# A change to a kernel

A Trainium2 kernel in raw Bass. Each change is traced through the code before it is run; then its result is given, and at the end why.

## The inputs

From the reference program:

~~~python
kernel_name = 'mk_cond_resid_d2_seqx_r8_5a005d'
~~~

The reference program's inputs, by name, type and shape:

~~~text
x: float32 [16, 128, 256]
cond_2048: float32 [16, 256]
L0_cond_W_ih: float32 [256, 768]
L0_cond_W_hh: float32 [256, 768]
L0_cond_b_ih: float32 [768]
L0_cond_b_hh: float32 [768]
L1_cond_ada_w: float32 [256, 1536]
L1_cond_ada_b: float32 [1536]
L1_cond_qkv_w: float32 [256, 6144]
L1_cond_qkv_b: float32 [6144]
L1_cond_out_w: float32 [2048, 256]
L1_cond_out_b: float32 [256]
L1_cond_ffn_w1: float32 [256, 1024]
L1_cond_ffn_b1: float32 [1024]
L1_cond_ffn_w2: float32 [1024, 256]
L1_cond_ffn_b2: float32 [256]
~~~

## The kernel

This version passes the check below. Parts that the changes do not touch are left out, as marked.

~~~python
import concourse.bass as bass
from concourse import mybir
from contextlib import ExitStack
import math
P = 128
B, T, D = 16, 128, 256
KD = D // P
GATES = 3 * D
GM = GATES // P
H, DH = 16, 128
INNER = H * DH
MLP = 4 * D
FM = MLP // P
ADA = 6 * D // P
QUAD = 4
NG = B // QUAD
N = QUAD * T
BS = 8
NBL = T // BS
GB = KD * B
assert BS * B == P
EPS = 1e-6
SCALE = DH ** -0.5
WCOLS = (3 * INNER * KD + H * D + KD * MLP + FM * D)
PB = 4
PC = WCOLS // (NBL * PB)
assert PC * PB * NBL == WCOLS
# ... lines 28 to 36 stand in the diff
AHEAD_PIECES = -(-2 * NA * KD * DH // PC)
LAG = 3
TILES = NG * FM
HALF = N // 2
ROWS_AT, BACK_AT = 13, 17
FORWARD, BACK, HIGH = {5: 0, 6: 1}, {10: 0, 11: 1}, {12: 0, 13: 1}
ROW_TILES = {2: (0, 0), 3: (0, 1), 4: (1, 0), 5: (1, 1)}
# ... lines 44 to 49 stand in the diff
B1 = BO + KD
B2 = B1 + FM
NB = B2 + KD
SH1, SC1, G1, SH2, SC2, G2 = (i * KD for i in range(6))
def build(nc, x, cols_in, gate_rows, W_ih, W_hh, ada_a, ada_r, ada_b, weights, out):
# ... lines 55 to 57 left out
    with ctx:
        def sb(name, shape, dt=f32, scope=ctx):
            return scope.enter_context(nc.sbuf_tensor(name, shape, dt))
# ... lines 61 to 70 left out
        xr = sb("xr", [P, KD, NBL, B * BS])
        y_hi = sb("y_hi", [P, KD, B, T], f16)
        y_lo = sb("y_lo", [P, KD, B, T], f16)
        qk_hi = sb("qk_hi", [P, NA, 2, B, T], f16)
        qk_lo = sb("qk_lo", [P, NA, 2, B, T], f16)
# ... lines 76 to 92 left out
        x32 = sb("x32", [P, 4, KD, P], f32, gru)
        xb_hi = sb("xb_hi", [P, 2, KD, P], f16, gru)
        xb_lo = sb("xb_lo", [P, 2, KD, P], f16, gru)
        hs = sb("hs", [P, 2, BS, GB, 2], f32, gru)
# ... lines 97 to 114 left out
        part = sb("part", [P, 3, QUAD])
# ... lines 116 to 120 left out
        nat0 = sb("nat0", [P, QUAD, D])
        xn = sb("xn", [P, QUAD, D])
        yf = sb("yf", [P, QUAD, KD, T])
        qT_hi = sb("qT_hi", [P, N], f16)
        qT_lo = sb("qT_lo", [P, N], f16)
        kT_hi = sb("kT_hi", [P, N], f16)
        kT_lo = sb("kT_lo", [P, N], f16)
        v_hi = sb("v_hi", [P, 3, N], f16)
        v_lo = sb("v_lo", [P, 3, N], f16)
        pT_hi = sb("pT_hi", [P, QUAD, T], f16)
        pT_lo = sb("pT_lo", [P, QUAD, T], f16)
        aT_hi = sb("aT_hi", [P, 2, N], f16)
        aT_lo = sb("aT_lo", [P, 2, N], f16)
        prob = sb("prob", [P, QUAD, T])
        p_hi = sb("p_hi", [P, N], f16)
        p_lo = sb("p_lo", [P, N], f16)
        mx = sb("mx", [P, QUAD])
        nmx = sb("nmx", [P, QUAD])
# ... lines 139 to 150 stand in the diff
        condR = small[:, NB + GB:NB + GB + GB * BS].rearrange("p (k r) -> p k r", k=KD)
        AT_O = KD * 3 * INNER
        AT_1 = AT_O + H * D
        AT_2 = AT_1 + KD * MLP
        wq_hi, wq_lo = (w[:, 0:AT_O].rearrange("p (n k c) -> p n k c", k=KD, c=DH) for w in (w_hi, w_lo))
# ... lines 156 to 170 left out
        (r_mm, hn_mm, z_mm, r_ok, z_ok, n_ok, npre_ok, u_ok, hhi_ok, h32_ok, hlo_ok) = sems(
            "r_mm hn_mm z_mm r_ok z_ok n_ok npre_ok u_ok hhi_ok h32_ok hlo_ok")
        xt_hi, xt_lo, xp_lo, qk_mm, qk_h, qk_l = sems("xt_hi xt_lo xp_lo qk_mm qk_h qk_l")
        xr_ok, lb_T, lb_st, lb_ag, lb_ve, lb_r, lb_a, lb_b, lb_B, lb_hi, lb_lo = sems(
# ... lines 175 to 185 left out
        halves = (slice(0, GATES // 2), slice(GATES // 2, GATES))
        r_bank, z_bank, n_bank = (bank[0], bank[3]), (bank[1], bank[6]), (bank[2], bank[7])
        r_cols, z_cols = ([ps[:, 0:BS * GB].rearrange("p (t j) -> p t j", t=BS) for ps in pair]
                          for pair in (r_bank, z_bank))
        n_cols = [ps[:, :].rearrange("p (t j s) -> p t j s", t=BS, s=2) for ps in n_bank]
# ... lines 191 to 199 stand in the diff
            return bank[4 if t == 2 else t % 2]
        def by_block(ap):
            return ap.rearrange("p j (n t) -> p j n t", t=BS)
        @block.sync
        def _(sp):
            def load_x(n):
                sp.dma_start(x32[:, n % 4, :, :], x[n, :, :, :]).then_inc(x_in[n % 4], 16)
            def load_pieces(r):
                sp.dma_start(stage[:, r % 2, :], weights[:, r * PB * PC:(r + 1) * PB * PC]).then_inc(stage_in[r % 2], 16)
            sp.dma_start(grow[:, :], gate_rows).then_inc(grow_in, 16)
            load_x(0)
            sp.dma_start(small[:, :], cols_in).then_inc(small_in, 16)
            sp.wait_ge(whh_in[0], 16)
            load_x(1)
            sp.wait_ge(whh_in[1], 16)
            sp.dma_start(adaw[:, :, :], ada_a).then_inc(adaw_in, 16)
            sp.dma_start(adab[:, :], ada_b[0:2 * D].unsqueeze(0).broadcast_to([P, 2 * D])).then_inc(adaw_in, 16)
            load_pieces(0)
            load_x(2)
            for r in range(NBL - 1):
                if r > 0:
                    sp.wait_ge(piece_lo, r * PB)
# ... lines 222 to 228 stand in the diff
                    sp.wait_ge(whh_l, 2 * KD)
                    sp.dma_start(adar, ada_r).then_inc(rest_in, 16)
            def turn(d):
                for half_ok, src, dst in ((p_h, p_hi, pT_hi), (p_l, p_lo, pT_lo)):
                    sp.wait_ge(half_ok, d + 1)
                    if d > 0:
                        sp.wait_ge(a_mm, d)
                    sp.dma_start_transpose(dst[:, :, :], src[:, :]).then_inc(p_turn, 16)
            for d in range(HEADS):
                turn(d)
            for g in range(NG - 1):
                sp.wait_ge(f_out, g * QUAD + QUAD)
                quad = slice(g * QUAD, (g + 1) * QUAD)
                sp.dma_start(out[:, :, quad, :], xr2[:, :, quad, :]).then_inc(y_out, 16)
            for j in range(QUAD):
                sp.wait_ge(f_out, (NG - 1) * QUAD + j + 1)
                b = (NG - 1) * QUAD + j
                sp.dma_start(out[:, :, b, :], xr2[:, :, b, :]).then_inc(y_out, 16)
            sp.wait_ge(y_out, 16 * (NG - 1 + QUAD))
        @block.gpsimd
        def _(pool):
# ... lines 250 to 256 left out
            add, sub, gtt = ALU.add, ALU.subtract, nc.gpsimd.tensor_tensor
            gtt(sel[:, :], ident[0:GK, 0:2 * GM], ident[0:GK, 32:32 + 2 * GM], add).then_inc(sel_ok, 1)
            pool.wait_ge(sel_ok, 1)
            gtt(selrz[:, :], sel[:, 0:4], sel[:, GM:GM + 4], add).then_inc(selrz_ok, 1)
# ... lines 261 to 265 left out
            nc.gpsimd.tensor_copy(pick[:, 0:2 * GB].rearrange("p (m b) -> p m b", b=B),
                                  selrz[:, :].unsqueeze(2).broadcast_to([GK, 4, B])).then_inc(pick_ok, 1)
# ... lines 268 to 276 left out
            def x_low(n):
                pool.wait_ge(xt_hi, n + 1)
                gtt(xb_lo[:, n % 2, :, :], x32[:, n % 4, :, :], xb_hi[:, n % 2, :, :], sub).then_inc(xp_lo, 1)
# ... lines 280 to 293 left out
            pool.wait_ge(lb_lo, NBL)
# ... lines 295 to 299 left out
            def norm_low(g):
                pool.wait_ge(ln_hi, 2 * g + 2)
                quad = slice(g * QUAD, (g + 1) * QUAD)
                gtt(y_lo[:, :, quad, :].rearrange("p k j t -> p j k t"), yf[:, :, :, :],
                    y_hi[:, :, quad, :].rearrange("p k j t -> p j k t"), sub).then_inc(ln_lo, 1)
            def sum_rest(g):
                quad = slice(g * QUAD, (g + 1) * QUAD)
                pool.wait_ge(o_res, KD * (g + 1))
                for k in range(KD):
                    gtt(xr_v[:, k, quad, :, :], xr_v[:, k, quad, :, :],
                        by_block(gb2[:, k, quad].unsqueeze(2).broadcast_to([P, QUAD, T])), add).then_inc(rest_a, 1)
# ... lines 311 to 322 left out
        def _(pe):
            def product(ps, w, a, start, stop):
                mm = nc.tensor.matmul
                mm(ps, w[0], a[0], start=start, stop=False, skip_group_check=True)
                mm(ps, w[1], a[0], start=False, stop=False, skip_group_check=True)
                return mm(ps, w[0], a[1], start=False, stop=stop, skip_group_check=True)
            def x_bias(n):
                for ps, at, width in ((r_bank, 0, GB), (z_bank, GB, GB), (n_bank, 2 * GB, 2 * GB)):
                    nc.tensor.matmul(ps[n % 2][:, 0:BS * width], gpair[:, :],
                                     pick[:, at:at + width].unsqueeze(1).broadcast_to([GK, BS, width]), start=True,
                                     stop=False, skip_group_check=True)
            def gate_cols(n, m):
                c = slice(m % 2 * B, (m % 2 + 1) * B)
                return (r_cols[n % 2][:, :, c], z_cols[n % 2][:, :, c], n_cols[n % 2][:, :, c, 1])[m // 2]
            def x_products(n, order):
                for m, k, i in order:
                    w, a = ((wih_hi, xb_hi), (wih_lo, xb_hi), (wih_hi, xb_lo))[i]
# ... lines 340 to 346 stand in the diff
            def rows_back(n):
                pe.wait_ge(lb_b, n + 1)
                for k in range(KD):
                    mm = nc.tensor.transpose(back_ps[:, k, :], rb[:, k * P:(k + 1) * P], ident[:, :])
                mm.then_inc(lb_B, 1)
            def row_modulation(half, k):
                mm = nc.tensor.matmul(bank[5 - half][:, 0:D], condR[:, k, :],
# ... lines 354 to 356 left out
            def modulation(m):
                for k in range(KD):
                    mm = nc.tensor.matmul(bank[4][:, m * B:(m + 1) * B], adar[:, k, (m - G1) * P:(m - G1 + 1) * P],
                                          condT[:, k, :], start=(k == 0), stop=(k == KD - 1))
                if m == ADA - 1:
# ... lines 362 to 372 left out
            early, middle, last = slice(0, T - 2 * BS), slice(T - 2 * BS, T - BS), slice(T - BS, T)
            def tall_parts(order, which, t):
                n = SLOTS.index((which, WHOLE[0]))
                ps = bank[which][:, :].rearrange("p (j t) -> p j t", j=QUAD)[:, :, t]
                for k, i in order:
                    w, y = ((wq_hi, y_hi), (wq_lo, y_hi), (wq_hi, y_lo))[i]
# ... lines 379 to 398 stand in the diff
                def high(m0, part=slice(None)):
                    for m, k, half in rows[part]:
                        w = slice((m0 + m) * P, (m0 + m + 1) * P)
                        nc.tensor.matmul(out(m0 + m), half[:, k, w], h_hi[:, k * B:(k + 1) * B, 1], start=False,
                                         stop=False, skip_group_check=True)
                def low(m0):
                    for m in range(2):
                        for k in range(KD):
                            mm = nc.tensor.matmul(out(m0 + m), whh_hi[:, k, (m0 + m) * P:(m0 + m + 1) * P],
                                                  h_lo[:, k * B:(k + 1) * B], start=False, stop=k == KD - 1,
                                                  skip_group_check=True)
                    return mm
                def out(m):
                    c = slice(m % 2 * B, (m % 2 + 1) * B)
# ... lines 413 to 416 left out
                high(2, slice(0, 2))
                pe.wait_ge(hlo_ok, t1)
                low(0).then_inc(r_mm, 1)
                low(4).then_inc(hn_mm, 1)
# ... lines 421 to 427 stand in the diff
                    gru_step(r, s)
                    if s == 0 and r > 0:
# ... lines 430 to 432 left out
                    elif s == 5 and r > 0:
                        rows_back(r - 1)
                    if r < NBL - 1:
# ... lines 436 to 438 left out
                                pe.wait_ge(xp_lo, r)
                        elif s == 2 and r == 0:
# ... lines 441 to 482 stand in the diff
                for j in range(QUAD):
                    for k in range(KD):
                        at = (j % 2 * KD + k) * P
                        mm = nc.tensor.transpose(bank[6 + j // 2][:, at:at + P], xr2[:, k, g * QUAD + j, :], ident[:, :])
                    if j % 2:
                        mm.then_inc(ln_T, 1)
            def norm_back(g):
                pe.wait_ge(ln_xn, 2 * g + 2)
                for j in range(QUAD):
                    for k in range(KD):
                        at = (j % 2 * KD + k) * P
                        mm = nc.tensor.transpose(bank[6 + j // 2][:, at:at + P], xn[:, j, k * P:(k + 1) * P], ident[:, :])
                    if j % 2:
                        mm.then_inc(ln_B, 1)
            def pair_rows(g, pair):
# ... lines 498 to 502 left out
                for i in range(2 * KD):
                    mm = nc.tensor.transpose(bank[4][:, i * P:(i + 1) * P], xr2[:, i % KD, g * QUAD + 2 * pair + i // KD, :],
                                             ident[:, :])
                mm.then_inc(ln_T, 1)
            def pair_back(g, pair):
# ... lines 508 to 512 left out
                for i in range(2 * KD):
                    k = i % KD
                    mm = nc.tensor.transpose(bank[4][:, i * P:(i + 1) * P], xn[:, 2 * pair + i // KD, k * P:(k + 1) * P],
                                             ident[:, :])
                mm.then_inc(ln_B, 1)
            def project_out(d):
# ... lines 519 to 525 stand in the diff
                    w = slice(head * D + k * P, head * D + (k + 1) * P)
                    mm = product(bank[6 + k][:, :], (wo_hi[:, w], wo_lo[:, w]), (aT_hi[:, d % 2, :], aT_lo[:, d % 2, :]),
                                 head == 0, head == H - 1)
                if head == H - 1:
                    mm.then_inc(o_mm, 1)
            def tall(d, which, free, ready):
                g, head = d // H, d % H
                pe.wait_ge(free, whole_before(d))
                w = SLOTS.index((which, head))
                for k in range(KD):
                    mm = product(bank[which][:, :], (wq_hi[:, w, k, :], wq_lo[:, w, k, :]),
                                 (y_hi[:, k, g * QUAD:(g + 1) * QUAD, :], y_lo[:, k, g * QUAD:(g + 1) * QUAD, :]),
# ... lines 538 to 543 left out
            def values(d):
# ... lines 545 to 547 left out
                w = SLOTS.index((2, head))
                for j in range(QUAD):
                    for k in range(KD):
                        mm = product(bank[2][:, j * DH:(j + 1) * DH],
                                     (y_hi[:, k, g * QUAD + j, :], y_lo[:, k, g * QUAD + j, :]),
                                     (wq_hi[:, w, k, :], wq_lo[:, w, k, :]), j == 0 and k == 0, k == KD - 1)
                mm.then_inc(v_mm, 1)
            def scores(d):
                g, head = d // H, d % H
                if head not in AHEAD:
# ... lines 558 to 564 stand in the diff
                    c = slice(j * T, (j + 1) * T)
                    if head in AHEAD:
                        e, b = AHEAD.index(head), g * QUAD + j
                        q, k = (tuple(half[:, e, part, b, :] for half in (qk_hi, qk_lo)) for part in range(2))
                    else:
                        q, k = (qT_hi[:, c], qT_lo[:, c]), (kT_hi[:, c], kT_lo[:, c])
                    mm = product(bank[3][:, c], q, k, j == 0, True)
                mm.then_inc(s_mm, 1)
            def attend(d):
# ... lines 574 to 576 left out
                for j in range(QUAD):
                    c = slice(j * T, (j + 1) * T)
# ... lines 579 to 619 left out
            for d in range(HEADS):
# ... lines 621 to 626 left out
                if i in AHEAD:
# ... lines 628 to 630 left out
                if i not in AHEAD:
# ... lines 632 to 636 left out
                if g > 0 and i in BACK:
                    pair_back(g - 1, BACK[i])
                if d == 0:
# ... lines 640 to 647 stand in the diff
                elif (d + 1) % H not in AHEAD:
                    queries(d + 1)
                if late:
# ... lines 651 to 676 left out
        def _(act):
            copy, ident_f = ACT.Copy, ACT.Identity
# ... lines 679 to 681 left out
            def x_high(n):
                act.wait_ge(x_in[n % 4], (n // 4 + 1) * 16)
                nc.scalar.activation(xb_hi[:, n % 2, :, :], x32[:, n % 4, :, :], copy).then_inc(xt_hi, 1)
            def y_high(n):
                act.wait_ge(lb_B, n + 1)
                nc.scalar.activation(y_hi[:, :, :, n * BS:(n + 1) * BS],
                                     back_ps.rearrange("p k (b t) -> p k b t", b=B), copy).then_inc(lb_hi, 1)
            def piece_high(j):
                r, i = j // PB, j % PB
                if i == 0:
# ... lines 692 to 703 stand in the diff
            def gate_high(hi, full, landed, done, k):
                act.wait_ge(landed[k], 16)
                for c in halves:
# ... lines 707 to 712 left out
            for r in range(NBL):
                for s in range(BS):
                    t1 = r * BS + (s + 1)
# ... lines 716 to 724 left out
                    if s == 1 and r < NBL - 2:
                        x_high(r + 2)
                    elif s in (2, 4, 6, 7):
# ... lines 728 to 743 stand in the diff
                b = slice(g * QUAD + 2 * half, g * QUAD + 2 * half + 2)
                nc.scalar.activation(y_hi[:, :, b, :].rearrange("p k j t -> p j k t"), yf[:, two, :, :], copy
                                     ).then_inc(ln_hi, 1)
            def gate_out(g, k, seqs=range(QUAD)):
                act.wait_ge(o_mm, g + 1)
                for j in seqs:
                    b = g * QUAD + j
                    op = nc.scalar.activation(gated[:, k, j, :], bank[6 + k][:, j * T:(j + 1) * T], ident_f,
                                              bias=gbo[:, k, b:b + 1], scale=ada[:, G1 + k, b:b + 1])
                if seqs[-1] == QUAD - 1:
                    op.then_inc(o_gated, 1)
            def norm_copy(g, pair):
                act.wait_ge(ln_T, 2 * g + pair + 1)
                nc.scalar.activation(nat0[:, 2 * pair:2 * pair + 2, :], bank[4][:, :].rearrange("p (j d) -> p j d", j=2),
# ... lines 758 to 763 left out
            def softmax(d):
# ... lines 765 to 767 left out
                for j in range(QUAD):
                    op = nc.scalar.activation(prob[:, j, :], bank[3][:, j * T:(j + 1) * T], ACT.Exp,
                                              bias=nmx[:, j:j + 1], scale=SCALE, accum_out=den[:, j:j + 1])
                op.then_inc(s_exp, 1)
            def query_high(d):
                act.wait_ge(q_mm, whole_before(d) + 1)
                act.wait_ge(s_mm, d)
                nc.scalar.activation(qT_hi[:, :], bank[0][:, :], ident_f,
                                     bias=bT[:, BQ + d % H:BQ + d % H + 1]).then_inc(q_h, 1)
            def key_high(d):
                act.wait_ge(k_mm, whole_before(d) + 1)
                nc.scalar.activation(kT_hi[:, :], bank[1][:, :], ident_f,
                                     bias=bT[:, BQ + H + d % H:BQ + H + d % H + 1]).then_inc(k_h, 1)
            def value_high(d):
                act.wait_ge(v_mm, d + 1)
                nc.scalar.activation(v_hi[:, d % 3, :], bank[2][:, :], copy).then_inc(v_h, 1)
            def attend_high(d):
                act.wait_ge(a_mm, d + 1)
                nc.scalar.activation(aT_hi[:, d % 2, :], bank[5][:, :], ident_f,
                                     bias=bT[:, BV + d % H:BV + d % H + 1]).then_inc(a_h, 1)
            def feed_forward(t, parts=(slice(0, N),)):
# ... lines 789 to 793 left out
                for i, c in enumerate(parts):
                    nc.scalar.activation(hf[:, a, c], up_bank(t)[:, c], ACT.Gelu,
                                         bias=bT[:, B1 + t % FM:B1 + t % FM + 1]).then_inc(f_gelu, 1)
                    act.wait_ge(f_gelu, t + i + 1)
                    nc.scalar.activation(hid_hi[:, a, c], hf[:, a, c], copy).then_inc(f_hi, 1)
            for d in range(HEADS):
                g, i = d // H, d % H
                if i not in AHEAD:
# ... lines 802 to 804 left out
                if i not in AHEAD:
                    key_high(d)
                if g > 0 and i == LAG:
                    gate_out(g - 1, 1)
# ... lines 809 to 816 stand in the diff
                    gate_out(g - 1, 0)
                if g > 0 and i in FORWARD:
                    norm_copy(g - 1, FORWARD[i])
# ... lines 820 to 836 left out
        def _(dve):
            tt, ts, stt = nc.vector.tensor_tensor, nc.vector.tensor_scalar, nc.vector.scalar_tensor_tensor
# ... lines 839 to 849 left out
            tt(gpair[32:GK, :], grow[32:GK, :], ghi[32:GK, :], ALU.subtract).then_inc(gpair_ok, 1)
            def gate_low(lo, full, hi, high, done, k):
                for i, c in enumerate(halves):
                    dve.wait_ge(high, 2 * k + i + 1)
                    tt(lo[:, k, c], full[:, k, c], hi[:, k, c], ALU.subtract).then_inc(done, 1)
            def x_low(n):
                dve.wait_ge(xt_hi, n + 1)
                tt(xb_lo[:, n % 2, :, :], x32[:, n % 4, :, :], xb_hi[:, n % 2, :, :], ALU.subtract).then_inc(xt_lo, 1)
# ... lines 858 to 861 left out
            copy(hs[:, 1, BS - 1, :, 1], cond_row).then_inc(state_ok, 1)
            copy(h_hi[:, :, 1], cond_row).then_inc(hhi_ok, 1)
            dve.wait_ge(state_ok, 1)
            dve.wait_ge(hhi_ok, 1)
# ... lines 866 to 876 stand in the diff
            def rows_var(n):
                dve.wait_ge(lb_st, n + 1)
# ... lines 879 to 881 left out
            def rows_scale(n):
                dve.wait_ge(lb_ag, n + 1)
                dve.wait_ge(rows_ok, 2)
                stt(ra[:, :], row_ps, mvb[:, 0:1], scale_rows[:, :], ALU.subtract, ALU.mult).then_inc(lb_a, 1)
            def rows_shift(n):
                dve.wait_ge(lb_a, n + 1)
                dve.wait_ge(lb_r, n + 1)
                stt(rb[:, :], ra[:, :], rsb[:, :], shift_rows[:, :], ALU.mult, ALU.add).then_inc(lb_b, 1)
            def y_low(n):
                dve.wait_ge(lb_hi, n + 1)
                at = slice(n * BS, (n + 1) * BS)
                tt(y_lo[:, :, :, at], back_ps.rearrange("p k (b t) -> p k b t", b=B), y_hi[:, :, :, at],
                   ALU.subtract).then_inc(lb_lo, 1)
            def row_modulation(half):
                dve.wait_ge(rows_mm, half + 1)
                if half == 0:
                    tt(shift_rows[:, :], bank[5][:, 0:D], adab[:, 0:D], ALU.add).then_inc(rows_ok, 1)
                else:
                    stt(scale_rows[:, :], bank[4][:, 0:D], 1.0, adab[:, D:2 * D], ALU.add, ALU.add
                        ).then_inc(rows_ok, 1)
            def modulation_sums():
                dve.wait_ge(ada_mm, 1)
                tt(ada[:, G1:ADA, :], bank[4][:, G1 * B:ADA * B].rearrange("p (m b) -> p m b", b=B),
                   bT[:, BA + G1:BA + ADA].unsqueeze(2).broadcast_to([P, ADA - G1, B]), ALU.add).then_inc(ada_add, 1)
            def modulation_gates():
                dve.wait_ge(ada_add, 1)
                nc.vector.tensor_scalar_add(ada[:, SC2:SC2 + KD, :], ada[:, SC2:SC2 + KD, :], 1.0).then_inc(ada_ok, 1)
# ... lines 909 to 921 stand in the diff
            for r in range(NBL):
                for s in range(BS):
                    t1 = r * BS + (s + 1)
                    dve.wait_ge(r_ok, t1)
                    dve.wait_ge(hn_mm, t1)
                    nc.vector.tensor_tensor_scan(npre[:, :, :].rearrange("p j s -> p (j s)"),
                                                 zr[:, :, :].rearrange("p j s -> p (j s)"),
                                                 n_bank[r % 2][:, s * 2 * GB:(s + 1) * 2 * GB], 0.0,
                                                 ALU.mult, ALU.add).then_inc(npre_ok, 1)
                    dve.wait_ge(z_ok, t1)
                    before = hs[:, 1 - r % 2, BS - 1, :, 1] if s == 0 else hs[:, r % 2, s - 1, :, 1]
                    tt(nu[:, :, 1], zg[:, :], before, ALU.mult).then_inc(u_ok, 1)
                    dve.wait_ge(u_ok, t1)
                    dve.wait_ge(n_ok, t1)
                    gates = (zz[:, :, :].rearrange("p j s -> p (j s)"), nu[:, :, :].rearrange("p j s -> p (j s)"),
                             0.0, ALU.mult, ALU.add)
                    nc.vector.tensor_tensor_scan(h_hi[:, :, :].rearrange("p j s -> p (j s)"), *gates
                                                 ).then_inc(hhi_ok, 1)
                    nc.vector.tensor_tensor_scan(hs[:, r % 2, s, :, :].rearrange("p j s -> p (j s)"), *gates
                                                 ).then_inc(h32_ok, 1)
                    dve.wait_ge(h32_ok, t1)
                    tt(h_lo[:, :], hs[:, r % 2, s, :, 1], h_hi[:, :, 1], ALU.subtract).then_inc(hlo_ok, 1)
                    if r > 0 and s in row_work:
# ... lines 945 to 971 stand in the diff
                if g < NG - 1:
                    dve.wait_ge(ln_nat, 2 * g + pair + 1)
                else:
# ... lines 975 to 977 left out
            def norm_var(g):
                dve.wait_ge(ln_st, g * QUAD + QUAD)
                even_mean, even_m2, odd_mean, odd_m2 = (st6[:, :, i] for i in (1, 2, 4, 5))
                tt(part[:, 0, :], even_mean, odd_mean, ALU.add).then_inc(ln_ag, 1)
                tt(part[:, 1, :], even_mean, odd_mean, ALU.subtract).then_inc(ln_ag, 1)
                tt(part[:, 2, :], even_m2, odd_m2, ALU.add).then_inc(ln_ag, 1)
                dve.wait_ge(ln_ag, g * 6 + 3)
                ts(mean[:, :], part[:, 0, :], 0.5, None, ALU.mult).then_inc(ln_ag, 1)
                stt(msq[:, :], part[:, 1, :], 0.25, part[:, 1, :], ALU.mult, ALU.mult).then_inc(ln_ag, 1)
                ts(mvar[:, :], part[:, 2, :], 1.0 / D, EPS, ALU.mult, ALU.add).then_inc(ln_ag, 1)
                dve.wait_ge(ln_ag, g * 6 + 6)
                tt(veps[:, :], msq[:, :], mvar[:, :], ALU.add).then_inc(ln_ve, 1)
# ... lines 990 to 1012 left out
            def value_low(d):
                dve.wait_ge(v_h, d + 1)
                tt(v_lo[:, d % 3, :], bank[2][:, :], v_hi[:, d % 3, :], ALU.subtract).then_inc(v_l, 1)
            def prob_low(d):
                dve.wait_ge(p_h, d + 1)
                tt(p_lo[:, :], flat_prob, p_hi[:, :], ALU.subtract).then_inc(p_l, 1)
# ... lines 1019 to 1024 left out
            def query_low(d):
                dve.wait_ge(q_h, whole_before(d) + 1)
                stt(qT_lo[:, :], bank[0][:, :], bT[:, BQ + d % H:BQ + d % H + 1], qT_hi[:, :], ALU.add,
                    ALU.subtract).then_inc(q_l, 1)
            def key_low(d):
                dve.wait_ge(k_h, whole_before(d) + 1)
                stt(kT_lo[:, :], bank[1][:, :], bT[:, BQ + H + d % H:BQ + H + d % H + 1], kT_hi[:, :], ALU.add,
                    ALU.subtract).then_inc(k_l, 1)
            def attend_low(d):
                dve.wait_ge(a_h, d + 1)
                stt(aT_lo[:, d % 2, :], bank[5][:, :], bT[:, BV + d % H:BV + d % H + 1], aT_hi[:, d % 2, :], ALU.add,
                    ALU.subtract).then_inc(a_l, 1)
# ... lines 1037 to 1041 left out
            def feed_forward(t, parts=(slice(0, N),)):
                for i, c in enumerate(parts):
                    dve.wait_ge(f_hi, t + i + 1)
                    tt(hid_lo[:, t % 2, c], hf[:, t % 2, c], hid_hi[:, t % 2, c], ALU.subtract).then_inc(f_lo, 1)
# ... lines 1046 to 1059 left out
            for d in range(HEADS):
# ... lines 1061 to 1077 left out
                    softmax(d - 1)
                if i not in AHEAD:
                    key_low(d)
# ... lines 1081 to 1088 stand in the diff
                    residual(g - 1, 0)
            score_max(HEADS - 1)
            softmax(HEADS - 1)
# ... lines 1092 to 1097 left out
            for t in range(3, TILES - 1):
# ... lines 1099 to 1101 left out
                elif t == FM + 2:
# ... lines 1103 to 1117 left out
def kernel(**inputs):
# ... lines 1119 to 1131 left out
    cond_rows = _np.repeat(cond_cols.reshape(P, GB), BS, axis=1)
# ... lines 1133 to 1135 left out
    weights = [_np.stack([qkv[:, :, which, head] for which, head in SLOTS], axis=1).reshape(P, -1)]
    weights += [by_partition(a[n]).reshape(P, -1) for n in ("out_w", "ffn_w1", "ffn_w2")]
    host = {
        "x": a["x"].reshape(B, NBL, BS, KD, P).transpose(1, 4, 3, 2, 0).reshape(NBL, P, KD, P),
# ... lines 1140 to 1142 left out
        "W_hh": by_partition(a["W_hh"]),
        "ada_a": ada_cols[:, :, :2 * D],
        "ada_r": ada_cols[:, :, 2 * D:],
# ... lines 1146 to 1152 stand in the diff
        arrays[f"in_{name}"] = v
        args.append(nc.dram_tensor(f"in_{name}", v.shape, mybir.dt.from_np(v.dtype), kind="ExternalInput").ap())
    args.append(nc.dram_tensor("out", (P, KD, B, T), mybir.dt.float32, kind="ExternalOutput").ap())
# ... lines 1156 to 1158 left out
    return _np.ascontiguousarray(y.transpose(2, 3, 1, 0).reshape(B, T, D))
~~~

## The check

Each version is built for the chip and then run in the instruction-level simulator with its race detector on. The run must end, and the outputs must be finite and agree with the reference within bounds. A version can fail by a data race, a semaphore race, a deadlock, NaN or inf, wrong values, a read of memory that it has not written, or a refusal by the build. The simulator fills memory that was never written with NaN and refuses most reads of bytes that still belong to an earlier tile.

## Change 1, to the kernel above

~~~diff
--- before.py
+++ after.py
@@ -28,9 +28,10 @@
 GK = 32 + 2 * GM
 QKV_PIECES = -(-3 * INNER * KD // PC)
 HEADS = NG * H
-AHEAD = (0, 14)
+AHEAD = (0, 8, 14)
 NA = len(AHEAD)
-ITEMS = NA * NBL
+ITEMS = [(e, n, 1) for n in range(NBL - 2) for e in range(NA)] + [(0, NBL - 2, 1), (0, NBL - 1, 1)]
+ITEMS += [(e, NBL - 2, 2) for e in range(1, NA)]
 WHOLE = [d for d in range(HEADS) if d % H not in AHEAD]
 SLOTS = [(which, head) for head in AHEAD for which in range(2)]
 SLOTS += [(which, head) for which in range(3) for head in range(H) if (which, head) not in SLOTS]
@@ -44,6 +45,9 @@
 ADA_AT = 3
 STATS, CENTRE, MODULATE = {6: 0, 7: 1}, {9: 0, 10: 1}, {11: 0, 12: 1}
 VAR = 8
+AHEAD_PLACE = {0: (0, (0, 1)), 2: (1, (0,)), 3: (1, (1,)), 5: (2, (0, 1))}
+AHEAD_HIGH = {0: 0, 3: 1, 5: 2}
+AHEAD_LOW = {0: (0, (0,)), 1: (0, (1,)), 4: (1, (0, 1)), 6: (2, (0, 1))}
 BI, BH, BA, BQ = 0, GM, 2 * GM, 2 * GM + ADA
 BV = BQ + 2 * H
 BO = BQ + 3 * H
@@ -139,12 +143,12 @@
         den = sb("den", [P, QUAD])
         rden = sb("rden", [P, QUAD])
         gated = sb("gated", [P, KD, QUAD, T])
-        hf = sb("hf", [P, 2, N])
         hid_hi = sb("hid_hi", [P, 2, N], f16)
         hid_lo = sb("hid_lo", [P, 2, N], f16)
         bank = [ctx.enter_context(nc.psum_tensor(f"bank{i}", [P, 512], f32)) for i in range(8)]
         wih32, whh32 = (w32[:, i * KD * GATES:(i + 1) * KD * GATES].rearrange("p (k c) -> p k c", k=KD) for i in range(2))
         adar = w32[:, 0:KD * 4 * D].rearrange("p (k c) -> p k c", k=KD)
+        hf = nat0[:, :, :].rearrange("p (a j) d -> p a (j d)", a=2)
         bT = small[:, 0:NB]
         cond_row = small[:, NB:NB + GB]
         condT = cond_row.rearrange("p (k b) -> p k b", k=KD)
@@ -191,9 +195,11 @@
         row_ps, back_ps = bank[5][:, 0:D], bank[5][:, D:2 * D].rearrange("p (k c) -> p k c", k=KD)
         xr_v = xr[:, :, :, :].rearrange("p k n (b t) -> p k b n t", b=B)
         flat_prob = prob[:, :, :].rearrange("p j t -> p (j t)")
-        def ahead_bank(e, n, part):
-            ps = bank[4] if n < NBL - 1 else bank[6 + e]
-            return ps[:, 2 * P + part * P:2 * P + (part + 1) * P].rearrange("p (b t) -> p b t", b=B)
+        def ahead_place(item, part):
+            e, n, blocks = ITEMS[item]
+            ps, width = bank[4 if n < NBL - 2 else (4, 7, 4)[e] if (e, n) != (0, NBL - 1) else 6], blocks * BS * B
+            at = slice((4 - 2 * blocks) * P + part * width, (4 - 2 * blocks) * P + (part + 1) * width)
+            return ps[:, at].rearrange("p (b t) -> p b t", b=B), slice(n * BS, (n + blocks) * BS)
         def whole_before(d):
             return sum(w < d for w in WHOLE)
         def up_bank(t):
@@ -222,7 +228,7 @@
                 load_pieces(r + 1)
                 if r + 3 < NBL:
                     if r > 0:
-                        sp.wait_ge(xr_ok, 2 * r)
+                        sp.wait_ge(xr_ok, r)
                     load_x(r + 3)
                 if r == 2:
                     sp.wait_ge(wih_l, 2 * KD)
@@ -340,7 +346,7 @@
                     nc.tensor.matmul(gate_cols(n, m), w[:, k, m * P:(m + 1) * P], a[:, n % 2, k, :], start=False,
                                      stop=False, skip_group_check=True)
             def rows_T(n):
-                pe.wait_ge(xr_ok, 2 * (n + 1))
+                pe.wait_ge(xr_ok, n + 1)
                 for k in range(KD):
                     mm = nc.tensor.transpose(row_ps[:, k * P:(k + 1) * P], xr[:, k, n, :], ident[:, :])
                 mm.then_inc(lb_T, 1)
@@ -379,20 +385,22 @@
                     mm = nc.tensor.matmul(ps, w[:, n, k, :], y[:, k, 0:QUAD, t], start=t.start == 0 and (k, i) == (0, 0),
                                           stop=(k, i) == (KD - 1, 2), skip_group_check=True)
                 return mm
-            def ahead(e, n, part):
-                if part == 0:
-                    pe.wait_ge(lb_lo, n + 1)
-                    if n < NBL - 1 and NA * n + e > 0:
-                        pe.wait_ge(qk_l, NA * n + e)
-                w = SLOTS.index((part, AHEAD[e]))
-                t = slice(n * BS, (n + 1) * BS)
-                for k in range(KD):
-                    mm = product(ahead_bank(e, n, part), (wq_hi[:, w, k, :], wq_lo[:, w, k, :]),
-                                 (y_hi[:, k, :, t], y_lo[:, k, :, t]), k == 0, k == KD - 1)
-                if part == 1:
-                    mm.then_inc(qk_mm, 1)
+            def ahead(item, parts=(0, 1)):
+                e = ITEMS[item][0]
+                for part in parts:
+                    ps, t = ahead_place(item, part)
+                    if part == 0:
+                        pe.wait_ge(lb_lo, t.stop // BS)
+                        if item > 0:
+                            pe.wait_ge(qk_l, min(item, ITEMS.index((0, NBL - 2, 1)) + 1))
+                    w = SLOTS.index((part, AHEAD[e]))
+                    for k in range(KD):
+                        mm = product(ps, (wq_hi[:, w, k, :], wq_lo[:, w, k, :]), (y_hi[:, k, :, t], y_lo[:, k, :, t]),
+                                     k == 0, k == KD - 1)
+                    if part == 1:
+                        mm.then_inc(qk_mm, 1)
             tall_rest = [(k, i) for k in range(KD) for i in range(3)]
-            tall_at = {1: (0, 3), 2: (3, 4), 3: (4, 5), 4: (5, 8), 5: (8, 9), 6: (9, 12)}
+            tall_at = (0, 0, 4, 5, 6, 9, 9, 12)
             def gru_step(r, s):
                 t1 = r * BS + (s + 1)
                 rows = [(m, k, half) for m in range(2) for k in range(KD) for half in (whh_hi, whh_lo)]
@@ -421,7 +429,7 @@
                 high(2, slice(2, 8))
                 low(2).then_inc(z_mm, 1)
             products = [(m, k, i) for m in range(GM) for k in range(KD) for i in range(3)]
-            share = (0, 0, 3, 8, 14, 25, 29, 34, 36)
+            share = (0, 0, 3, 9, 15, 25, 25, 31, 36)
             share_0 = (0, 0, 0, 0, 6, 11, 16, 26, 36)
             for r in range(NBL):
                 for s in range(BS):
@@ -441,42 +449,37 @@
                             pe.wait_ge(xt_lo, 2)
                         now = share if r > 0 else share_0
                         x_products(r + 1, products[now[s]:now[s + 1]])
-                    if s == 0 and r > 1:
-                        ahead(0, r - 2, 1)
-                    elif s in (2, 3) and r > 1 and NA > 1:
-                        ahead(1, r - 2, s - 2)
-                    elif s == 7 and r > 0:
-                        if r == 1:
+                    if r > 1 and s in AHEAD_PLACE:
+                        if r == 2 and s == 0:
                             pe.wait_ge(piece_lo, AHEAD_PIECES)
-                        elif r == NBL - 1:
+                        elif r == NBL - 3 and s == 5:
                             pe.wait_ge(ada_add, 1)
-                        ahead(0, r - 1, 0)
+                        e, parts = AHEAD_PLACE[s]
+                        ahead(NA * (r - 2) + e, parts)
+                    elif s == 7 and r == NBL - 1:
+                        ahead(NA * (NBL - 2))
                     if r == 0 and s in ROW_TILES:
                         if s == 2:
                             pe.wait_ge(adaw_in, 32)
                             pe.wait_ge(small_in, 16)
                         row_modulation(*ROW_TILES[s])
-                    elif r == NBL - 1 and s in tall_at:
+                    elif r == NBL - 1 and s < 7:
                         if s == 1:
                             pe.wait_ge(piece_lo, QKV_PIECES)
                             pe.wait_ge(lb_lo, NBL - 2)
-                        for i in range(*tall_at[s]):
+                        for i in range(tall_at[s], tall_at[s + 1]):
                             tall_parts(tall_rest[i % 6:i % 6 + 1], i // 6, early)
-                    elif G1 <= r - ADA_AT < ADA and s == 6:
+                    elif G1 <= r - ADA_AT < ADA and s == 7:
                         if r - ADA_AT == G1:
                             pe.wait_ge(rest_in, 16)
                         pe.wait_ge(qk_l, NA * (r - 1))
                         modulation(r - ADA_AT)
             rows_T(NBL - 1)
-            ahead(0, NBL - 2, 1)
             pe.wait_ge(lb_lo, NBL - 1)
             for which in range(2):
                 tall_parts(tall_rest, which, middle)
             rows_back(NBL - 1)
-            for part in range(2 * NA - 2):
-                ahead(1, NBL - 2, part)
-            for part in range(2):
-                ahead(0, NBL - 1, part)
+            ahead(ITEMS.index((0, NBL - 1, 1)))
             def norm_rows(g):
                 pe.wait_ge(o_res, KD * (g + 1))
                 pe.wait_ge(ln_y, 2 * g)
@@ -519,7 +522,7 @@
                 g, head = d // H, d % H
                 pe.wait_ge(a_l, d + 1)
                 if d == 0:
-                    pe.wait_ge(qk_l, ITEMS)
+                    pe.wait_ge(qk_l, len(ITEMS))
                 for k in range(KD):
                     if g > 0 and head == 0:
                         pe.wait_ge(o_gated, KD * (g - 1) + k + 1)
@@ -558,7 +561,7 @@
                     pe.wait_ge(q_l, whole_before(d) + 1)
                     pe.wait_ge(k_l, whole_before(d) + 1)
                 elif d == 0:
-                    pe.wait_ge(qk_l, NA * (NBL - 1) + 1)
+                    pe.wait_ge(qk_l, ITEMS.index((0, NBL - 1, 1)) + 1)
                 if d > 0:
                     pe.wait_ge(s_exp, d)
                 for j in range(QUAD):
@@ -640,8 +643,8 @@
                     scores(0)
                     tall_parts(tall_rest, 0, last).then_inc(q_mm, 1)
                     tall_parts(tall_rest, 1, last).then_inc(k_mm, 1)
-                    for part in range(2 * NA - 2):
-                        ahead(1, NBL - 1, part)
+                    for e in range(1, NA):
+                        ahead(ITEMS.index((e, NBL - 2, 2)))
                 elif d == HEADS - 1:
                     pe.wait_ge(q_l, len(WHOLE))
                     up(0)
@@ -692,12 +695,13 @@
                     act.wait_ge(stage_in[r % 2], (r // 2 + 1) * 16)
                 nc.scalar.activation(w_hi[:, j * PC:(j + 1) * PC], stage[:, r % 2, i * PC:(i + 1) * PC], copy
                                      ).then_inc(piece_hi, 1)
-            def ahead_high(e, n):
-                act.wait_ge(qk_mm, NA * n + e + 1)
-                t = slice(n * BS, (n + 1) * BS)
+            def ahead_high(item):
+                e = ITEMS[item][0]
+                act.wait_ge(qk_mm, item + 1)
                 for part in range(2):
+                    ps, t = ahead_place(item, part)
                     at = BQ + part * H + AHEAD[e]
-                    op = nc.scalar.activation(qk_hi[:, e, part, :, t], ahead_bank(e, n, part), ident_f, bias=bT[:, at:at + 1])
+                    op = nc.scalar.activation(qk_hi[:, e, part, :, t], ps, ident_f, bias=bT[:, at:at + 1])
                 op.then_inc(qk_h, 1)
             act.wait_ge(zero_ok, 1)
             nc.scalar.activation(zg[:, :], zr[:, :, 0], ACT.Sigmoid).then_inc(table_ok, 1)
@@ -728,16 +732,12 @@
                         piece_high(r * PB + (2, 4, 6, 7).index(s))
                     elif s == 5 and r > 0:
                         y_high(r - 1)
-                    elif s == 0 and r > 1:
-                        ahead_high(0, r - 2)
-                    elif s == 3 and r > 1 and NA > 1:
-                        ahead_high(1, r - 2)
+                    if r > 1 and s in AHEAD_HIGH:
+                        ahead_high(NA * (r - 2) + AHEAD_HIGH[s])
             nc.scalar.activation(spare[:, :], nhalf[:, :], ACT.Exp)
-            ahead_high(0, NBL - 2)
+            ahead_high(NA * (NBL - 2))
             y_high(NBL - 1)
-            if NA > 1:
-                ahead_high(1, NBL - 2)
-            ahead_high(0, NBL - 1)
+            ahead_high(ITEMS.index((0, NBL - 1, 1)))
             def norm_high(g, half):
                 act.wait_ge(ln_y, 2 * g + half + 1)
                 two = slice(2 * half, 2 * half + 2)
@@ -809,8 +809,8 @@
                 if d > 0:
                     prob_high(d - 1)
                 value_high(d)
-                if d == 1 and NA > 1:
-                    ahead_high(1, NBL - 1)
+                if 0 < d < NA:
+                    ahead_high(ITEMS.index((d, NBL - 2, 2)))
                 if d > 1:
                     attend_high(d - 2)
                 if g > 0 and i == LAG - 1:
@@ -866,11 +866,11 @@
             tt(h_lo[:, :], cond_row, h_hi[:, :, 1], ALU.subtract).then_inc(hlo_ok, 1)
             for k in range(KD):
                 gate_low(whh_lo, whh32, whh_hi, whh_h, whh_l, k)
-            def rows_sum(n, t):
-                dve.wait_ge(h32_ok, n * BS + t.stop)
-                tt(xr[:, :, n, :].rearrange("p k (b t) -> p k b t", b=B)[:, :, :, t],
-                   x32[:, n % 4, :, :].rearrange("p k (t b) -> p k b t", b=B)[:, :, :, t],
-                   hs[:, n % 2, t, :, 1].rearrange("p t (k b) -> p k b t", b=B), ALU.add).then_inc(xr_ok, 1)
+            def rows_sum(n):
+                dve.wait_ge(h32_ok, (n + 1) * BS)
+                tt(xr[:, :, n, :].rearrange("p k (b t) -> p k b t", b=B),
+                   x32[:, n % 4, :, :].rearrange("p k (t b) -> p k b t", b=B),
+                   hs[:, n % 2, :, :, 1].rearrange("p t (k b) -> p k b t", b=B), ALU.add).then_inc(xr_ok, 1)
             def rows_stats(n):
                 dve.wait_ge(lb_T, n + 1)
                 nc.vector.bn_stats(stb[:, :], row_ps).then_inc(lb_st, 1)
@@ -909,13 +909,13 @@
                 for dst, gate_tile, bias in ((gbo, G1, BO), (gb2, G2, B2)):
                     tt(dst[:, :, :], ada[:, gate_tile:gate_tile + KD, :], spread(bT[:, bias:bias + KD], KD), ALU.mult
                        ).then_inc(ada_ok, 1)
-            def ahead_low(e, n, parts=range(2)):
-                t = slice(n * BS, (n + 1) * BS)
+            def ahead_low(item, parts=(0, 1)):
+                e = ITEMS[item][0]
+                dve.wait_ge(qk_h, item + 1)
                 for part in parts:
+                    ps, t = ahead_place(item, part)
                     at = BQ + part * H + AHEAD[e]
-                    dve.wait_ge(qk_h, NA * n + e + 1)
-                    op = stt(qk_lo[:, e, part, :, t], ahead_bank(e, n, part), bT[:, at:at + 1], qk_hi[:, e, part, :, t],
-                             ALU.add, ALU.subtract)
+                    op = stt(qk_lo[:, e, part, :, t], ps, bT[:, at:at + 1], qk_hi[:, e, part, :, t], ALU.add, ALU.subtract)
                     if part == 1:
                         op.then_inc(qk_l, 1)
             row_work = {0: rows_stats, 1: rows_var, 2: rows_scale, 3: rows_shift, 5: y_low}
@@ -945,27 +945,22 @@
                         row_work[s](r - 1)
                     if r == 0 and s == 0:
                         x_low(1)
-                    if s < 2 and r > 1:
-                        ahead_low(0, r - 2, [s])
-                    elif s in (4, 5) and r > 1:
-                        ahead_low(1, r - 2, [s - 4])
-                    elif s == 6:
-                        rows_sum(r, slice(0, 6))
-                    elif s == 7:
-                        rows_sum(r, slice(6, BS))
+                    if r > 1 and s in AHEAD_LOW:
+                        e, parts = AHEAD_LOW[s]
+                        ahead_low(NA * (r - 2) + e, parts)
+                    if s == 7:
+                        rows_sum(r)
                     if r == 0 and s in (3, 5):
                         row_modulation(s // 5)
-                    elif r == NBL - 1 and s == 5:
+                    elif r == NBL - 3 and s == 4:
                         modulation_sums()
                     elif r == NBL - 1 and s == 7:
                         modulation_gates()
             for s, work in row_work.items():
                 if s == 5:
-                    ahead_low(0, NBL - 2)
+                    ahead_low(NA * (NBL - 2))
                 work(NBL - 1)
-            if NA > 1:
-                ahead_low(1, NBL - 2)
-            ahead_low(0, NBL - 1)
+            ahead_low(ITEMS.index((0, NBL - 1, 1)))
             def rows(g, j):
                 return nat0[:, j, :] if g < NG - 1 else bank[6 + j // 2][:, j % 2 * D:(j % 2 + 1) * D]
             def norm_stats(g, pair):
@@ -1081,8 +1076,8 @@
                 if d > 0:
                     prob_low(d - 1)
                 value_low(d)
-                if d == 1 and NA > 1:
-                    ahead_low(1, NBL - 1)
+                if 0 < d < NA:
+                    ahead_low(ITEMS.index((d, NBL - 2, 2)))
                 if d > 1:
                     attend_low(d - 2)
                 if g > 0 and i == LAG:
@@ -1146,7 +1141,7 @@
         "ada_b": a["ada_b"],
         "weights": _np.concatenate(weights, axis=1),
     }
-    nc = _bacc.Bacc("TRN2", target_bir_lowering=False, num_devices=1)
+    nc = _bacc.Bacc("TRN2", target_bir_lowering=False, num_devices=1, dynamic_dma_scratch_size=1024)
     arrays, args = {}, []
     for name, value in host.items():
         v = _np.ascontiguousarray(value)
~~~

### Trace

1. Hunks in order.
- AHEAD grows to three heads and ITEMS becomes a list. This touches NA, SLOTS, WHOLE and AHEAD_PIECES.
- Place/high/low tables are added beside the unchanged `ADA_AT = 3`.
- `hf` becomes a view of `nat0`.
- `ahead_place` picks bank 4, 6 or 7.
- The `xr_ok` waits in sync and in `rows_T` are halved.
- `ahead(item, parts)` and the `tall_at` and `share` tables are rewritten.
- PE loop: new ahead places, `ada_add` wait moved to r = NBL-3, s = 5, and modulation moved from s = 6 to s = 7.
- The PE tail, the `qk_l` totals and the d = 0 aheads change.
- ACT: `ahead_high` takes items. DVE: one `rows_sum`, `ahead_low` takes items, and `modulation_sums` moves from r = NBL-1, s = 5 to r = NBL-3, s = 4.
- The DMA scratch size becomes 1024.

2. Item numbering. NBL = 16 and NA = 3, so ITEMS holds 14*3 = 42 entries (index 3n+e), then 42 = (0,14,1), 43 = (0,15,1), 44 = (1,14,2), 45 = (2,14,2), 46 in all. The loop uses 3(r-2)+e for r = 2..15, which is 0..41. Item 42 is PE's `ahead(NA * (NBL - 2))` at r = 15, s = 7, item 43 the tail, and 44 and 45 come at d = 0. ACT and DVE visit them in the same order: 42, 43, then `d` = 1, 2 giving 44, 45. The counts agree.

3. Space. `qk_hi` and `qk_lo` each grow from 2*2*16*128*2 = 16384 to 24576 bytes, +16384 together. `hf` gives back 4096 and the scratch is reduced by 16384-1024 = 15360 if the default is the usual 16 KiB. Summed tensor by tensor the net is -3072 bytes, so a kernel that fitted likely still fits. Whether Pool issues DMAs that need the scratch lies in left-out lines.

4. Is the `hf` alias ordered? `nat0` is [P,4,256] fp32, and the view is [P,2,512], the old shape. `rows(g, j)` reads `nat0` only for g < 3, centred by DVE at i = 9, 10 of the next group. ACT first writes `hf` after `up(0)`, issued at d = 63 behind `pe.wait_ge(q_l, len(WHOLE))`. `q_l` reaches that value from DVE work later than the centring. No overlap is seen.

5. Weights. PC = 20480/64 = 320, so AHEAD_PIECES = ceil(1536/320) = 5. The fifth piece is made high at r = 1, s = 2, before PE's wait at r = 2, s = 0. SLOTS reorders host and device alike. This holds.

6. x rows. At trip r, `load_x(r + 3)` overwrites slot (r-1)%4, last read by `rows_sum(r-1)`, whose increment makes `xr_ok` = r. The wait is r. `rows_T(n)` waits n+1, matching one increment per block. For n = 15 it is 16, met at the last s = 7.

7. Bank 4 in the loop. Ahead items use columns 256..511 and modulation uses 64..191. A `start` clears the whole bank's bits on its quadrants, so could an open group be cut? Each item's group closes within its own product calls, and modulation waits `qk_l >= NA * (r - 1)`, all items through e = 2 of trip r. DVE's item e = 2 is at s = 6, before PE's s = 7, so that wait can be met and no DVE or ACT read overlaps. Item 45 has width 256 per part and covers the whole bank, including the modulation columns. It needs those sums read first.

8. The tables. `tall_at` gives ranges 0-0, 0-4, 4-5, 5-6, 6-9, 9-9, 9-12 for s = 0..6: twelve, none repeated. `share` ends at 36 with nine entries, so s = 7 indexes 8 legally. Both close.

9. Now the moved modulation sums. Who supplies the value? `modulation_sums` starts `dve.wait_ge(ada_mm, 1)`. On PE the tiles are issued by `elif G1 <= r - ADA_AT < ADA and s == 7`, `modulation(r - ADA_AT)`. G1 = 2*KD = 4, ADA = 6*256//128 = 12, and ADA_AT = 3. First trip: r = 7, m = 4. Middle: r = 10, m = 7. Last: r = 14, m = 11. The final-tile branch is `if m == ADA - 1:`, that is m = 11. Its body is left out, but it is the printed place where the completion of the modulation tiles can be marked. So `ada_mm` becomes 1 only after r = 14, s = 7.

10. DVE reaches `elif r == NBL - 3 and s == 4: modulation_sums()` at r = 13, s = 4. By then PE can have issued m = 9 at most (r = 12). m = 10 is due at r = 13, s = 7 and m = 11 at r = 14, s = 7. DVE's queue is in order, so it holds there, before the scans of r = 13, s = 5.

11. Can PE go on without DVE? `gru_step(13, 5)` still runs on h from s = 4, which DVE issued before the blocked wait. After it, PE meets `pe.wait_ge(ada_add, 1)` at r = 13, s = 5. `ada_add` is incremented only by the add inside `modulation_sums`, behind the blocked wait. Even without that wait, step s = 6 needs `pe.wait_ge(hlo_ok, t1)` with an h that DVE never writes. PE therefore never reaches r = 14. DVE waits on PE's m = 11, and PE waits on DVE's sum. In the version before, the sum stood at r = 15, s = 5, after r = 14, so the same ADA_AT worked; the move by two trips lacks a matching earlier start of the tiles.

12. Does anything else break first? The other moved waits (`xr_ok`, `qk_l`, `piece_lo`) are met in trips 0..12, and the bank 4 handovers are ordered by `qk_mm`, `qk_h` and `qk_l`. The remaining hidden point is Pool's DMA use with the small scratch, which printed lines do not show.

13. Weighing. The circular wait at r = 13 is independent of schedule and arises from `ADA_AT = 3` against `r == NBL - 3`. No race or value error is found ahead of it. The forecast is that the run stops with DVE waiting for `ada_mm` and PE waiting for `ada_add`. The remaining doubt is the left-out body of the m = 11 branch.

Verdict before the run: it deadlocks (chance of passing: 3 in 100).

### Result

The version deadlocked.

~~~text
DeadlockException: Deadlock detected!
simulate(): machine quiescent with 19 timeline(s) still parked — deadlock:
  core 0 I-118: parked on SemWait { wait: SyncWait { sync_type: semaphore, id: 136, ant_name: Some("piece_lo"), wait_mode: sem_ge_imm, wait_value: Some(56), wait_reg: None }, receive_overhead_ns: 0 }
  core 0 I-13380: parked on SemWait { wait: SyncWait { sync_type: semaphore, id: 143, ant_name: Some("npre_ok"), wait_mode: sem_ge_imm, wait_value: Some(110), wait_reg: None }, receive_overhead_ns: 8 }
  core 0 I-16476: parked on SemWait { wait: SyncWait { sync_type: semaphore, id: 132, ant_name: Some("ada_mm"), wait_mode: sem_ge_imm, wait_value: Some(1), wait_reg: None }, receive_overhead_ns: 7 }
[cut]
~~~

## Trying a fix

Steps 9 to 11 found this fault: DVE is parked on `ada_mm` >= 1, and `npre_ok` >= 110 is r = 13, s = 5, whose scan stands behind `modulation_sums`. `piece_lo` >= 56 is sync at r = 14. The message is cut. The tiles must end by r = 12, hence `ADA_AT = 1`.

~~~diff
--- before.py
+++ after.py
@@ -43,5 +43,5 @@
 FORWARD, BACK, HIGH = {5: 0, 6: 1}, {10: 0, 11: 1}, {12: 0, 13: 1}
 ROW_TILES = {2: (0, 0), 3: (0, 1), 4: (1, 0), 5: (1, 1)}
-ADA_AT = 3
+ADA_AT = 1
 STATS, CENTRE, MODULATE = {6: 0, 7: 1}, {9: 0, 10: 1}, {11: 0, 12: 1}
 VAR = 8
~~~

Tiles 4 to 11 now run at r = 5 to 12, s = 7, so the last precedes the sum at r = 13, s = 4. The `qk_l` wait still counts NA * (r - 1) items. `rest_in` is requested at sync's r = 2, ahead of r = 5. No space changes. The d = 0 items, the `hf` alias and the small scratch ran in no earlier trip and could hide a second fault; the printed waits there look sound. Chance of passing: 82 in 100.

The patched version passed the check.

The run confirms that `ADA_AT = 1` cures the deadlock and that nothing behind it fails the check; the patched version was not run on a chip. The new `ADA_AT` adds no wait and gives up no part of the change. The forecast says that the "small scratch ran in no earlier trip", but `dynamic_dma_scratch_size=1024` was already in force in the deadlocked run. The run did not test `hf`, the new items or the scratch alone.

## Why change 1 failed

The rule comes from the code: each wait needs an increment from work that does not itself need anything behind that wait. Each engine takes its own instruction stream in order, so a chip would hang as well (not run). Before the change the sum stood at r = 15, s = 5, after tile 11 at r = 14, which protected these lines.

The trace in hindsight. The forecast was right, and by the real cause. Steps 9 to 11 decided it, and they hold. Step 9 rested on the left-out body of `if m == ADA - 1:`; the parked `ada_mm` wait and the pass of the patched version support its reading. Step 3 took the default scratch size only as a condition, and Pool's DMA use was left open; the patched version keeps the scratch of 1024, so the check does not object. PE's own wait on `ada_add` is not in the printed part of the message.

To carry over. When a consumer is moved to an earlier trip of a software-pipelined loop, compute the trip and slot of the producer's last piece from its offset constant, and check that it can be issued and completed without needing, directly or through another engine, anything behind the consumer's wait.
